# A change to a kernel

A Trainium2 kernel in raw Bass. Each change is traced through the code before it is run; then its result is given, and at the end why.

## The inputs

From the reference program:

~~~python
kernel_name = 'mk_recurrent_d1_jaxref_r4_7fabcd'
_drawn_inputs = setup_inputs
def setup_inputs(seed: int=0):
    np.random.seed(seed)
    _w = jnp.asarray
    def _L0_attn_setup():
        import jax, jax.numpy as jnp
        import numpy as np
        B, S, D = (4, 512, 256)
        SCALE = 1.0 / np.sqrt(D)
        key = jax.random.key(seed)
        k1, k2, k3 = jax.random.split(key, 3)
        x = jax.random.normal(k1, (B, S, D), dtype=jnp.float32)
        bound = 1.0 / np.sqrt(D)
        W_qk = jax.random.uniform(k2, (D, D), minval=-bound, maxval=bound, dtype=jnp.float32)
        W_v = jax.random.uniform(k3, (D, D), minval=-bound, maxval=bound, dtype=jnp.float32)
        alibi_slope = jnp.full((1,), 0.5, dtype=jnp.float32)
        return {'x': x, 'W_qk': W_qk, 'W_v': W_v, 'alibi_slope': alibi_slope}
    _L0_attn_in = _L0_attn_setup()
    def _L0_ffn_setup():
        import math
        import jax, jax.numpy as jnp
        import numpy as np
        B, S, D, F, E = (8, 512, 256, 1024, 8)
        CAPACITY_FACTOR = 1.0
        key = jax.random.key(seed)
        k1, k2, k3, k4 = jax.random.split(key, 4)
        x = jax.random.normal(k1, (B, S, D), dtype=jnp.float32)
        Wr = jax.random.normal(k2, (D, E), dtype=jnp.float32) * (1.0 / math.sqrt(D))
        W1 = jax.random.normal(k3, (E, D, F), dtype=jnp.float32) * (1.0 / math.sqrt(D))
        W2 = jax.random.normal(k4, (E, F, D), dtype=jnp.float32) * (1.0 / math.sqrt(F))
        return {'x': x, 'Wr': Wr, 'W1': W1, 'W2': W2}
    _L0_ffn_in = _L0_ffn_setup()
    _d = {'L0_attn_x': _L0_attn_in['x'], 'L0_attn_W_qk': _L0_attn_in['W_qk'], 'L0_attn_W_v': _L0_attn_in['W_v'], 'L0_attn_alibi_slope': _L0_attn_in['alibi_slope'], 'L0_ffn_Wr': _L0_ffn_in['Wr'], 'L0_ffn_W1': _L0_ffn_in['W1'], 'L0_ffn_W2': _L0_ffn_in['W2']}
    _x0 = _d['L0_attn_x']
    _d['L0_attn_x'] = jax.random.normal(jax.random.fold_in(jax.random.key(seed), 1), (2, 2048, 256), dtype=_x0.dtype)
    del _x0
    return _d
def setup_inputs(seed=0):
    import zlib
    import numpy as np
    out = dict(_drawn_inputs(seed))
    spreads = {}
    factors = {'L0_attn_W_qk': 3.262}
    for name, (base, spread) in spreads.items():
        noise = np.random.default_rng([zlib.crc32(name.encode()), seed]).standard_normal(out[name].shape)
        drawn = base * np.exp(spread * noise) if base else spread * noise
        out[name] = jnp.asarray(drawn.astype(out[name].dtype))
    for name, factor in factors.items():
        out[name] = (out[name] * factor).astype(out[name].dtype)
    return out
~~~

## The kernel

This version passes the check below. Parts that the changes do not touch are left out, as marked.

~~~python
from contextlib import ExitStack
import concourse.bass as bass
from concourse import mybir
P = 128
B, S, D = 2, 2048, 256
E, F = 8, 1024
T = B * S
CAP = T // E
KD = D // P
NT = S // P
TILES = B * NT
GT = 4
GTOK = GT * P
NG = NT // GT
GROUPS = B * NG
NF = F // P
SJ = CAP // P
ROW = D + 8
# ... lines 19 to 22 left out
PIECES = WCOLS // PIECE
X_UP = 2.0 ** 2
ACC_DOWN = 2.0 ** -8 / X_UP
W_TOP = 14
E_TOP = 4
UNDO = 2.0 ** 8
SM_SCALE = 2.0 ** -4
P_UP = 2.0 ** 14
VCOLS = D + 2
EPS = 1e-5
HALVED = 6
PICK, SPLIT, QRY, VAL = -2, -1, 0, KD
RANK = HALVED
UNITS = HALVED + 1
LATE = GROUPS - 1
REST = TILES - GT
HB = 4
NX = 3
# ... lines 41 to 44 left out
F16 = mybir.dt.float16
I32 = mybir.dt.int32
# ... lines 47 to 62 left out
def layer_kernel(nc, x, w_qk, w_v, slope, w_r, w_e, out, slots, rows, tops, gates):
    with ExitStack() as ctx:
        def sb(name, shape, dt=F32):
            return ctx.enter_context(nc.sbuf_tensor(name, shape, dt))
        def sem(name):
            return ctx.enter_context(nc.semaphore(name))
# ... lines 69 to 75 stand in the diff
        wqk_h = sb("wqk_h", [P, KD, D], F16)
        wqk_l = sb("wqk_l", [P, KD, D], F16)
        wvr_h = sb("wvr_h", [P, KD, D + E], F16)
        wvr_l = sb("wvr_l", [P, KD, D + E], F16)
# ... lines 80 to 82 left out
        small_exp = sb("small_exp", [P, 3])
        small_up = sb("small_up", [P, 3])
        small_dn = sb("small_dn", [P, 3])
        score_mul = sb("score_mul", [P, 1])
        bias_mul = sb("bias_mul", [P, 1])
        value_mul = sb("value_mul", [P, 1])
        logit_mul = sb("logit_mul", [P, 1])
        empty = sb("empty", [P, ROW])
        xg = [sb(f"xg{k}", [P, GT, D]) for k in range(2)]
        so = [sb(f"so{k}", [P, GT, D]) for k in range(2)]
        xn = sb("xn", [P, GT, D])
# ... lines 94 to 96 left out
        halves = [xnr[k][:, :, 0:D].bitcast(F16) for k in range(NX)]
        xn_h = [halves[k][:, :, 0:D] for k in range(NX)]
        xn_l = [halves[k][:, :, D:2 * D] for k in range(NX)]
        note = [xnr[k][:, :, D:ROW] for k in range(NX)]
        stats = sb("stats", [P, GT, 6])
        mv = [sb(f"mv{k}", [P, GT, 2]) for k in range(2)]
        var = [sb(f"var{k}", [P, GT]) for k in range(2)]
        power = sb("power", [P, GT])
        rec = sb("rec", [P, GT])
        sq = sb("sq", [P, GT])
        sqv = sb("sqv", [P, GT])
        newton = sb("newton", [P, GT])
        rstd = [sb(f"rstd{k}", [P, GT]) for k in range(2)]
        xT = sb("xT", [P, NG + 1, GT, 2 * KD, P], F16)
# ... lines 111 to 162 left out
        hid_h = sb("hid_h", [P, HB, CAP], F16)
        hid_l = sb("hid_l", [P, HB, CAP], F16)
        gate = sb("gate", [P, SJ, D])
# ... lines 166 to 176 stand in the diff
        small_in = sem("small_in")
        slope_in = sem("slope_in")
# ... lines 179 to 182 left out
        slots_out = [sem(f"slots_out{k}") for k in range(NX)]
# ... lines 184 to 188 left out
        xT_in = [sem(f"xT_in{k}") for k in range(NX)]
# ... lines 190 to 193 left out
        consts_made = sem("consts_made")
        small_maxed = sem("small_maxed")
        small_turned = sem("small_turned")
# ... lines 197 to 203 stand in the diff
        values_ready = sem("values_ready")
        ready = sem("ready")
        bias_raw = sem("bias_raw")
        pool_step = sem("pool_step")
        dve_step = sem("dve_step")
        var_made = sem("var_made")
# ... lines 210 to 217 stand in the diff
        aux_read = sem("aux_read")
# ... lines 219 to 225 stand in the diff
        prob_set = sem("prob_set")
        slot_made = sem("slot_made")
# ... lines 228 to 319 left out
        def share(tiles, t, c):
            at = [q for q in range(2 * PIECES) if tiles[q] == t]
# ... lines 322 to 332 stand in the diff
            eng.sem_inc(passed, 1)
        @block.sync
        def _(sp):
            sp.dma_start(wsmall[:, 0], w_qk.rearrange("(k p) n -> p k n", p=P)).then_inc(small_in, 16)
            sp.dma_start(wsmall[:, 2, :, 0:E], w_r.rearrange("(k p) n -> p k n", p=P)).then_inc(small_in, 16)
            sp.dma_start(slope_c[:, :], slope.rearrange("(o n) -> o n", o=1).partition_broadcast(P)
                         ).then_inc(slope_in, 16)
# ... lines 340 to 344 left out
            def turn(g):
                at = key_slot(g // NG, g % NG)
# ... lines 347 to 354 stand in the diff
                sp.dma_start(out_g[g], xg[k][:, :, :]).then_inc(out_first[k], 16)
# ... lines 356 to 364 stand in the diff
            def group_s(g):
                sp.wait_ge(s_made, g * GT + GT)
                sp.dma_start(rows_g[g][:, :, D:2 * D], so[g % 2][:, :, :]).then_inc(rows_s[g % 2], 16)
# ... lines 368 to 377 left out
                sp.dma_start(wraw[k][:, :, :], w_k[e]).then_inc(w_in[k], 16)
            sp.wait_ge(small_in, 48)
# ... lines 380 to 389 stand in the diff
                    if g:
                        group_s(g - 1)
# ... lines 392 to 402 left out
                if t == FIRST_ROWS:
                    for k in range(NX):
                        sp.wait_ge(slots_out[k], len(range(k, GROUPS, NX)) * GT * 16)
# ... lines 406 to 414 left out
            for e in range(E):
                if e + 3 < E:
                    next_weights(e + 3)
# ... lines 418 to 424 stand in the diff
                if j < 2:
                    sp.wait_ge(mixed_pool, j + 1)
                else:
                    sp.wait_ge(mixed_dve, j - 1)
                sp.dma_start(out_g[LATE][:, j, :], last_s[:, j, :]).then_inc(out_last, 16)
            sp.wait_ge(out_last, GT * 16)
        @block.gpsimd
        def _(pool):
            g_ = nc.gpsimd
            count = [0]
            def step(ins):
                count[0] += 1
                ins.then_inc(pool_step, 1)
            def settle():
                pool.wait_ge(pool_step, count[0])
            step(g_.memset(empty[:, :], 0.0))
            settle()
            g_.memset(empty[:, D + TCOL:D + TCOL + 1], NOWHERE).then_inc(consts_made, 1)
            step(g_.memset(ident[:, :], 0.0))
            step(g_.memset(ones[:, :], 1.0))
            step(g_.memset(power[:, :], -0.5))
# ... lines 446 to 453 stand in the diff
                    allow_small_or_imprecise_dtypes=True).then_inc(consts_made, 1)
            g_.iota(taken[:, :], pattern=[[CAP, E]], base=0, channel_multiplier=0,
                    allow_small_or_imprecise_dtypes=True).then_inc(consts_made, 1)
            g_.iota(token[:, :], pattern=[[P, GT]], base=0, channel_multiplier=1,
                    allow_small_or_imprecise_dtypes=True).then_inc(consts_made, 1)
            for k in range(NX):
                g_.memset(note[k], 0.0).then_inc(consts_made, 1)
# ... lines 461 to 485 stand in the diff
                last.then_inc(xn_made, 1)
            def route(g):
                pool.wait_ge(aux_read, unit_no(g, RANK) + 1)
                step(g_.tensor_tensor(place[:, :, :], counts[:, 0:GT, :],
                                      taken[:, :].unsqueeze(1).to_broadcast([P, GT, E]), ALU.add))
# ... lines 491 to 500 left out
                step(g_.tensor_scalar(far[:, :], slot[:, :], -NOWHERE, None, ALU.add))
                step(g_.tensor_tensor(room[:, :], slot[:, :], limit[:, :], ALU.subtract))
                settle()
                step(g_.tensor_scalar(keep[:, :], room[:, :], 0.0, None, ALU.is_lt))
                settle()
# ... lines 506 to 521 stand in the diff
            pool.sem_inc(put_over, 1)
            for g in range(GROUPS):
                k = g % NX
# ... lines 525 to 531 stand in the diff
                settle()
                step(g_.tensor_scalar(token[:, :], token[:, :], float(GTOK), None, ALU.add))
# ... lines 534 to 566 left out
            def expert(e, k):
                for j in range(SJ):
# ... lines 569 to 571 left out
                    g_.tensor_tensor(b[:, D:2 * D], gate[:, j, :], b[:, D:2 * D], ALU.mult).then_inc(gated, 1)
# ... lines 573 to 594 left out
            for j in range(2):
                pool.wait_ge(s_made, REST + j + 1)
                g_.tensor_tensor(last_s[:, j, :], last_s[:, j, :], last_g[:, j, :], ALU.mult).then_inc(last_product, 1)
                pool.wait_ge(last_product, j + 1)
                g_.tensor_tensor(last_s[:, j, :], last_s[:, j, :], last_in[:, j, :], ALU.add).then_inc(mixed_pool, 1)
# ... lines 600 to 602 left out
        def _(dve):
            v = nc.vector
            count = [0]
            def step(ins):
                count[0] += 1
                ins.then_inc(dve_step, 1)
                dve.wait_ge(dve_step, count[0])
            def norm_stats(g, tiles):
                k = g % 2
                if 0 in tiles:
                    dve.wait_ge(x_in[k], (g // 2 + 1) * 16)
                for j in tiles:
                    last = v.bn_stats(stats[:, j, :], xg[k][:, j, :])
                if tiles:
# ... lines 617 to 625 stand in the diff
                v.tensor_scalar(var[g % 2][:, :], mv[g % 2][:, :, 1], EPS, None, ALU.add).then_inc(var_made, 1)
# ... lines 627 to 657 stand in the diff
            v.tensor_reduce(small_max[:, 2:3], wsmall[:, 2, :, 0:E], AX.XY, ALU.max, apply_absolute_value=True
                            ).then_inc(small_maxed, 1)
            def scales(top, exp, up, dn, bits=W_TOP):
                step(v.tensor_scalar(exp, top, 2.0 ** -100, None, ALU.max))
                step(v.tensor_scalar(exp.bitcast(I32), exp.bitcast(I32), 0x7F800000, None, ALU.bitwise_and))
# ... lines 663 to 681 stand in the diff
                dve.wait_ge(small_hi, 1)
                v.scalar_tensor_tensor(wqk_l[:, :, :], wsmall[:, 0], small_up[:, 0:1], wqk_h[:, :, :],
                                       ALU.mult, ALU.subtract).then_inc(ready, 1)
            def value_weights():
# ... lines 686 to 688 left out
                for k in range(KD):
                    dve.wait_ge(small_hi, 3 + k)
                    last = v.scalar_tensor_tensor(wvr_l[:, k, 0:D], tr_ps[k][:, 0:D], small_up[:, 1:2],
                                                  wvr_h[:, k, 0:D], ALU.mult, ALU.subtract)
                last.then_inc(values_ready, 1)
            def unit(g, n):
                if n == SPLIT:
                    split(g)
                    return
                if n == PICK:
                    choose(g)
                    return
                u = unit_no(g, n)
                a, at = aux[u % 2], key_slot(g // NG, g % NG)
                if g == 1 and n < VAL:
                    norm_stats(2, range(2 * n, 2 * n + 2))
                if n < HALVED:
                    dve.wait_ge(hi_made, half_no(g, n) + 1)
                if n < VAL:
                    v.scalar_tensor_tensor(qT_l[g % 2][:, n - QRY, :], a[:, :], ACC_DOWN, qT_h[g % 2][:, n - QRY, :],
                                           ALU.mult, ALU.subtract).then_inc(aux_read, 1)
                    if (g, n) == (1, VAL - 1):
                        norm_var(2)
                elif n < RANK:
                    j = n - VAL
                    v.scalar_tensor_tensor(v_l[:, at, j, :], a[:, 0:D], ACC_DOWN, v_h[:, at, j, 0:D],
                                           ALU.mult, ALU.subtract).then_inc(aux_read, 1)
                else:
                    dve.wait_ge(aux_full, u + 1)
                    v.tensor_copy(counts[:, :, :], a[:, 0:(GT + 1) * E].rearrange("p (j e) -> p j e", e=E)
                                  ).then_inc(aux_read, 1)
# ... lines 720 to 736 left out
            def score(t, c):
                n, w, k = chunk_no(t, c), chunk_blocks(t, c) * P, t % 2
                lo = S - P - t % NT * P + c * GTOK
                dve.wait_ge(score_full, n + 1)
                if (t, c) == (GT, 0):
                    dve.wait_ge(bias_rest, 1)
                last = v.tensor_tensor_reduce(sc[:, k, c * GTOK:c * GTOK + w], score_bank(t, n)[:, 0:w],
                                              bias[:, lo:lo + w], score_mul[:, 0:1], 3e38, ALU.add, ALU.min,
                                              cmin[:, k, c:c + 1])
                last.then_inc(score_read, 1)
                if c == chunks(t) - 1:
                    dve.wait_ge(score_read, n + 1)
                    if c:
                        v.tensor_reduce(rmin[:, k:k + 1], cmin[:, k, 0:c + 1], AX.X, ALU.min
                                        ).then_inc(least_made, 1)
                    else:
                        dve.sem_inc(least_made, 1)
            def low(t, c):
                n, w = chunk_no(t, c), chunk_blocks(t, c) * P
                cols = slice(c * GTOK, c * GTOK + w)
# ... lines 757 to 759 left out
            def finish(t):
# ... lines 761 to 763 left out
                if t >= REST + 2:
# ... lines 765 to 769 left out
                    v.tensor_tensor(last_s[:, j, :], last_s[:, j, :], last_in[:, j, :], ALU.add).then_inc(mixed_dve, 1)
# ... lines 771 to 773 left out
                v.tensor_scalar(so[g % 2][:, t % GT, :], pv_ps[k][:, 0:D], rinv[:, k:k + 1], value_mul[:, 0:1],
                                ALU.mult, ALU.mult).then_inc(s_made, 1)
            def largest(buf, q):
                m, cols = piece(q)
# ... lines 778 to 786 left out
            def scale(e, k):
# ... lines 788 to 796 left out
            def split_low(buf, e, k, q):
                m, cols = piece(q)
                dve.wait_ge(w_hi, e * 2 * PIECES + q + 1)
                v.scalar_tensor_tensor(w_l[k][:, m, cols], buf[:, m, cols], wup[k][:, m:m + 1], w_h[k][:, m, cols],
                                       ALU.mult, ALU.subtract).then_inc(w_lo, 1)
            def take_rows(e):
# ... lines 803 to 807 left out
                v.tensor_scalar(pk[k][:, :], enote[k][:, :, PCOL], ymul[k][:, 0:1], None, ALU.mult)
                v.tensor_scalar(get_idx[k][:, :], enote[k][:, :, TCOL], float(REST * P - 1), None, ALU.min)
                v.tensor_copy(put_idx[k][:, :], enote[k][:, :, TCOL]).then_inc(idx_made, 1)
            def hidden(m, f):
# ... lines 812 to 834 stand in the diff
                for c in steps(t):
                    if c < coming(t) and not ahead_of_low(t, c):
                        score(t + 1, c)
# ... lines 838 to 903 left out
        def _(act):
            a_ = nc.scalar
            act.dma_start(wsmall[:, 1], w_v.rearrange("(k p) n -> p k n", p=P)).then_inc(small_in, 16)
            act.dma_start(xg[0][:, :, :], x_g[0]).then_inc(x_in[0], 16)
            act.wait_ge(small_in, 48)
            act.dma_start(xg[1][:, :, :], x_g[1]).then_inc(x_in[1], 16)
            act.wait_ge(consts_made, 1)
            act.dma_start(slots.rearrange("(k p) r -> p k r", p=P),
                          empty[:, :].unsqueeze(1).to_broadcast([P, T // P, ROW])).then_inc(slots_empty, 16)
            def split(g):
# ... lines 914 to 928 stand in the diff
            def unit(g, n):
                if n == RANK:
                    return
                if n == SPLIT:
                    split(g)
                    return
                u = unit_no(g, n)
                a, at = aux[u % 2], key_slot(g // NG, g % NG)
                act.wait_ge(aux_full, u + 1)
                if n < VAL:
                    a_.activation(qT_h[g % 2][:, n - QRY, :], a[:, :], ACT.Copy, scale=ACC_DOWN).then_inc(hi_made, 1)
                else:
                    if g >= 2 and n == VAL:
                        act.wait_ge(below_made, g - 1)
                    a_.activation(logits[:, g % 2, n - VAL, :], a[:, D:D + E], ACT.Copy, scale=logit_mul[:, 0:1]
                                  ).then_inc(logits_made, 1)
                    a_.activation(v_h[:, at, n - VAL, 0:D], a[:, 0:D], ACT.Copy, scale=ACC_DOWN).then_inc(hi_made, 1)
            def probs(t, cs):
                k = t % 2
                act.wait_ge(least_made, t + 1)
                for c in cs:
                    cols = slice(c * GTOK, c * GTOK + chunk_blocks(t, c) * P)
# ... lines 951 to 957 left out
            def split_high(buf, e, k, q):
                m, cols = piece(q)
                act.wait_ge(w_scaled, e + 1)
                a_.activation(w_h[k][:, m, cols], buf[:, m, cols], ACT.Copy, scale=wup[k][:, m:m + 1]
                              ).then_inc(w_hi, 1)
            def hidden(m, f):
# ... lines 964 to 994 stand in the diff
                for c in steps(t):
                    if c < chunks(t):
# ... lines 997 to 1014 left out
            act.wait_ge(consts_made, 1)
# ... lines 1016 to 1018 left out
            def expert(e):
# ... lines 1020 to 1035 left out
                for j in range(SJ):
                    act.wait_ge(y_full, e * (SJ // 2) + j // 2 + 1)
                    act.wait_ge(done_made, e * SJ + SJ)
                    a_.activation(gate[:, j, :], y_ps[k][j], ACT.Silu, scale=pk[k][:, j:j + 1]).then_inc(gate_made, 1)
# ... lines 1040 to 1044 left out
        def _(pe):
            def product(ps, a_h, a_l, b_h, b_l, first, last, shared=False):
                pe.matmul(ps, a_h, b_h, start=first, stop=False, skip_group_check=shared)
                pe.matmul(ps, a_h, b_l, start=False, stop=False, skip_group_check=shared)
                return pe.matmul(ps, a_l, b_h, start=False, stop=last, skip_group_check=shared)
            def unit(g, n):
                if n < QRY:
                    return
                u = unit_no(g, n)
                a, at = aux[u % 2], key_slot(g // NG, g % NG)
                if u >= 2:
# ... lines 1056 to 1072 stand in the diff
                    j = n - VAL
                    for d in range(KD):
                        last = product(a[:, 0:D + E], xT[:, at, j, d, :], xT[:, at, j, KD + d, :],
                                       wvr_h[:, d, :], wvr_l[:, d, :], d == 0, d == KD - 1)
                else:
                    pe.wait_ge(chosen_made, g + 1)
                    pe.matmul(a[:, 0:GT * E], before[:, :], chosen[:, :, :], start=True, stop=False,
                              skip_group_check=True)
                    for j in range(GT - 1):
                        pe.matmul(a[:, (j + 1) * E:GT * E], ones[:, :],
                                  chosen[:, j:j + 1, :].to_broadcast([P, GT - 1 - j, E]),
                                  start=False, stop=False, skip_group_check=True)
                    for j in range(GT):
                        last = pe.matmul(a[:, GT * E:GT * E + E], ones[:, :], chosen[:, j, :], start=False,
                                         stop=j == GT - 1, skip_group_check=True)
                last.then_inc(aux_full, 1)
            def score(t, c):
                n, m, w, g = chunk_no(t, c), chunk_blocks(t, c), chunk_blocks(t, c) * P, t // GT
                at = key_slot(t // NT, c)
                if c == 0 and t % GT == 0:
                    pe.wait_ge(aux_read, unit_no(g, VAL - 1) + 1)
                if n >= 2:
                    pe.wait_ge(score_read, n - 1)
                rows_ = slice(t % GT * P, (t % GT + 1) * P)
                for d in range(KD):
                    last = product(score_bank(t, n)[:, 0:w], qT_h[g % 2][:, d, rows_], qT_l[g % 2][:, d, rows_],
                                   xT[:, at, 0:m, d, :], xT[:, at, 0:m, KD + d, :], d == 0, d == KD - 1)
                last.then_inc(score_full, 1)
# ... lines 1101 to 1109 left out
            def values(t, c):
                n, at = chunk_no(t, c), key_slot(t // NT, c)
                pe.wait_ge(pT_lo, n + 1)
                if c == chunks(t) - 1:
                    pe.wait_ge(aux_read, unit_no(t // GT, VAL + t % GT) + 1)
# ... lines 1115 to 1126 left out
            def up(e, f, k, first=False):
# ... lines 1128 to 1132 left out
                for d in range(KD):
                    cols = slice(d * F + f * P, d * F + (f + 1) * P)
# ... lines 1135 to 1137 left out
            def down(e, f, k, tiles=range(SJ)):
# ... lines 1139 to 1142 left out
                cols = slice(f * D, (f + 1) * D)
# ... lines 1144 to 1149 left out
            def warm_up(n):
                for _ in range(n):
                    pe.matmul(sc_ps[0][:, :], ones[:, :], before[:, :].unsqueeze(1).to_broadcast([P, 4, P]),
# ... lines 1153 to 1166 stand in the diff
                for j in range(KD):
                    last = pe.transpose(tr_ps[k][:, j * P:(j + 1) * P], wsmall[:, 1, j, k * P:(k + 1) * P], ident[:, :])
                last.then_inc(wv_turned, 1)
            pe.wait_ge(small_maxed, 1)
            pe.transpose(small_turn, small_max[:, :], ident[:, :]).then_inc(small_turned, 1)
# ... lines 1172 to 1189 stand in the diff
                for c in steps(t):
                    if c < coming(t):
                        score(t + 1, c)
# ... lines 1193 to 1206 left out
            def expert(e):
                k, o, more = e % 2, 1 - e % 2, e + 1 < E
                for f in range(NF):
# ... lines 1210 to 1220 left out
                    if more and e and f == 1:
                        pe.wait_ge(w_repeated, e)
                        pe.wait_ge(w_scaled, e + 1)
                        pe.transpose(w_back, wrep[:, :], ident[0:2, 0:2]).then_inc(w_told, 1)
                    if e + 2 < E and f == NF - 1:
# ... lines 1226 to 1228 left out
                        pe.transpose(w_turn, wmax[:, :], ident[:, :]).then_inc(w_turned, 1)
# ... lines 1230 to 1266 left out
~~~

## The check

Each version is built for the chip and then run in the instruction-level simulator with its race detector on. The run must end, and the outputs must be finite and agree with the reference within bounds. A version can fail by a data race, a semaphore race, a deadlock, NaN or inf, wrong values, a read of memory that it has not written, or a refusal by the build. The simulator fills memory that was never written with NaN and refuses most reads of bytes that still belong to an earlier tile. The race detector takes semaphore waits and drains, with what follows from them, as order. Queue order serves between TensorE's matmuls and transposes, except in the row-tile case below; on another engine it does not order a compute instruction's write after an earlier compute instruction's read, whatever the distance. It also counts as data races, when nothing orders them, two engines on one PSUM bank and 32-partition quadrant, reads included; two matmuls from different row tiles of one tiling mode into one bank and quadrant; and two Pool instructions in which different Q7 cores both read or both write the same 16 partitions, the cores being counted from each operand's start partition. A wait on an engine's compute instruction covers its earlier compute instructions. Most reads of SBUF or PSUM bytes last written under another tensor's name are refused, padding included.

## Change 1, to the kernel above

~~~diff
--- before.py
+++ after.py
@@ -69,7 +69,6 @@
         ident = sb("ident", [P, P])
         before = sb("before", [P, P], F16)
         ones = sb("ones", [P, P], F16)
-        ident_h = sb("ident_h", [P, P], F16)
         ranks = sb("ranks", [P, GT, E])
         bias = sb("bias", [P, S])
         slope_c = sb("slope_c", [P, 1])
@@ -166,11 +165,15 @@
         wall = gate.rearrange("p j d -> p (j d)")[:, 0:2 * P]
         back = [[backs[:, j, :] for j in range(SJ)],
                 [xg[j // 2].rearrange("p g d -> p (g d)")[:, j % 2 * 2 * D:(j % 2 + 1) * 2 * D] for j in range(SJ)]]
-        warm = sb("warm", [P, 4])
+        warm = sb("warm", [P, 5])
+        root = sb("root", [P, GT])
+        seed = [sb(f"seed{k}", [P, GT]) for k in range(2)]
+        seed_sq = sb("seed_sq", [P, GT])
+        seed_sqv = sb("seed_sqv", [P, GT])
         bank = [ctx.enter_context(nc.psum_tensor(f"bank{k}", [P, 512], F32)) for k in range(8)]
         sc_ps, tr_ps, pv_ps, aux = bank[0:2], bank[2:4], bank[4:6], bank[6:8]
         small_turn, small_back = bank[1][0:3, 0:P], bank[6][:, 0:3]
-        x_ps = [pv_ps[h][:, :].bitcast(F16) for h in range(2)]
+        x_ps = pv_ps
         w_turn, w_back = aux[0][0:2, 0:P], aux[1][:, 0:2]
         y_ps = [[bank[2 + 2 * k + j // 2][:, j % 2 * D:(j % 2 + 1) * D] for j in range(SJ)] for k in range(2)]
         x_in = [sem(f"x_in{k}") for k in range(2)]
@@ -197,7 +200,7 @@
         small_repeated = sem("small_repeated")
         small_spread = sem("small_spread")
         wv_turned = sem("wv_turned")
-        bias_made = sem("bias_made")
+        bias_scaled = sem("bias_scaled")
         masked = sem("masked")
         small_scaled = sem("small_scaled")
         small_hi = sem("small_hi")
@@ -210,8 +213,13 @@
         rstd_made = sem("rstd_made")
         xn_made = sem("xn_made")
         x_turned = sem("x_turned")
-        xT_front = sem("xT_front")
-        xT_rear = sem("xT_rear")
+        root_made = sem("root_made")
+        seed_made = sem("seed_made")
+        mean_made = sem("mean_made")
+        square_made = sem("square_made")
+        xT_hi = sem("xT_hi")
+        xT_lo = sem("xT_lo")
+        rows_back = [sem(f"rows_back{k}") for k in range(2)]
         xn_hi = sem("xn_hi")
         xn_lo = sem("xn_lo")
         aux_full = sem("aux_full")
@@ -219,7 +227,6 @@
         hi_made = sem("hi_made")
         logits_made = sem("logits_made")
         bias_rest = sem("bias_rest")
-        xn_rest = sem("xn_rest")
         below_made = sem("below_made")
         lexp_made = sem("lexp_made")
         chosen_made = sem("chosen_made")
@@ -322,11 +329,16 @@
             return [at[k] for k in part(len(at), t, c)]
         def piece(q):
             return q // PIECES, slice(q % PIECES * PIECE, (q % PIECES + 1) * PIECE)
-        def parts(g):
-            step = {0: 1, 1: 2}.get(g, GT)
-            return [slice(j, j + step) for j in range(0, GT, step)]
-        def parts_to(g, j):
-            return {0: j + 1, 1: GT + 1 + j // 2}.get(g, GT + 1 + g)
+        def var_to(g):
+            return 1 if g == 0 else g + 2
+        def tile_rows(g, h):
+            return xT[:, g, 2 * h:2 * h + 2, 0:KD, :], xT[:, g, 2 * h:2 * h + 2, KD:2 * KD, :]
+        def turned_tiles(h):
+            return x_ps[h][:, :].rearrange("p (j k t) -> p j k t", j=2, k=KD)
+        def made_to(g):
+            return g * GT + GT if g < 2 else GT + GT + g - 1
+        def rows_to(g):
+            return g - 1
         def turned_to(g):
             return ((g - 2) // NX + 1) * GT * 16
         def apart(eng):
@@ -347,8 +359,13 @@
                 if g > NG:
                     sp.wait_ge(score_full, chunk_no(NT, 0))
                 for j in range(GT):
-                    sp.wait_ge(xn_lo, parts_to(g, j))
+                    sp.wait_ge(xn_lo, rows_to(g))
                     sp.dma_start_transpose(xT[:, at, j, :, :], halves[g % NX][:, j, :]).then_inc(xT_in[g % NX], 16)
+            def rows_of(g):
+                sp.wait_ge(xT_lo, 2 * g + 2)
+                for j in range(GT):
+                    sp.dma_start_transpose(halves[g][:, j, :].rearrange("p (b d) -> p b d", d=P),
+                                           xT[:, g, j, :, :].rearrange("p b t -> p (b t)")).then_inc(rows_back[g], 16)
             def group_out(g):
                 k, n = g % 2, (g // 2 + 1) * 16
                 sp.wait_ge(x_in[k], n)
@@ -356,9 +373,7 @@
                 sp.dma_start(rows_g[g][:, :, 0:D], xg[k][:, :, :]).then_inc(rows_x[k], 16)
             def group_in(g):
                 k, n = g % 2, (g // 2 + 1) * 16
-                sp.wait_ge(xn_made, parts_to(g, GT - 1))
-                if g == 1:
-                    sp.wait_ge(xn_rest, 1)
+                sp.wait_ge(xn_made, made_to(g))
                 sp.wait_ge(out_first[k], n)
                 sp.wait_ge(rows_x[k], n)
                 sp.dma_start(xg[k][:, :, :], x_g[g + 2]).then_inc(x_in[k], 16)
@@ -380,10 +395,13 @@
             group_out(0)
             group_in(0)
             sp.dma_start(raw[:, :, :], w_k[0]).then_inc(w_in[1], 16)
+            rows_of(0)
             for t in range(REST):
                 g = t // GT
                 if t % GT == 0 and g + 1 < LATE and g + 1 != NG + 1:
                     group_out(g + 1)
+                if t == 1:
+                    rows_of(1)
                 if t % GT == 1:
                     if g + 1 <= NG:
                         group_in(g + 1)
@@ -418,7 +436,7 @@
                 if e + 2 < E:
                     next_rows(e + 2)
                 if e == E - 2:
-                    sp.wait_ge(xn_lo, parts_to(LATE, GT - 1))
+                    sp.wait_ge(xn_lo, rows_to(LATE))
                     sp.dma_start(last_in[:, :, :], x_g[LATE]).then_inc(last_x, 16)
                 gates_out(e)
             for j in range(GT):
@@ -446,8 +464,6 @@
             settle()
             g_.affine_select(out=ident[:, :], in_=ident[:, :], compare_op=ALU.not_equal, fill=1.0, base=0,
                              pattern=[[-1, P]], channel_multiplier=1).then_inc(consts_made, 1)
-            g_.affine_select(out=ident_h[:, :], in_=ones[:, :], compare_op=ALU.is_equal, fill=0.0, base=0,
-                             pattern=[[-1, P]], channel_multiplier=1).then_inc(consts_made, 1)
             g_.affine_select(out=before[:, :], in_=ones[:, :], compare_op=ALU.is_gt, fill=0.0, base=0,
                              pattern=[[1, P]], channel_multiplier=-1).then_inc(consts_made, 1)
             g_.iota(ranks[:, :, :], pattern=[[0, GT], [-1, E]], base=E, channel_multiplier=0,
@@ -461,25 +477,29 @@
             g_.memset(v_h[:, :, :, D:D + 1], 1.0).then_inc(consts_made, 1)
             g_.iota(bias[:, :], pattern=[[1, S]], base=P - S, channel_multiplier=-1,
                     allow_small_or_imprecise_dtypes=True).then_inc(bias_raw, 1)
-            def inverse(g):
+            def refined(g, near):
                 k = g % 2
-                pool.wait_ge(var_made, g + 1)
-                if g:
-                    pool.wait_ge(rstd_made, g)
-                step(g_.tensor_tensor(rec[:, :], var[k][:, :], power[:, :], ALU.pow))
-                settle()
-                step(g_.tensor_tensor(sq[:, :], rec[:, :], rec[:, :], ALU.mult))
+                step(g_.tensor_tensor(sq[:, :], near[:, :], near[:, :], ALU.mult))
                 settle()
                 step(g_.tensor_tensor(sqv[:, :], sq[:, :], var[k][:, :], ALU.mult))
                 settle()
                 step(g_.tensor_scalar(newton[:, :], sqv[:, :], -0.5, 1.5, ALU.mult, ALU.add))
                 settle()
-                g_.tensor_tensor(rstd[k][:, :], newton[:, :], rec[:, :], ALU.mult).then_inc(rstd_made, 1)
+                g_.tensor_tensor(rstd[k][:, :], newton[:, :], near[:, :], ALU.mult).then_inc(rstd_made, 1)
+            def inverse(g):
+                pool.wait_ge(var_made, var_to(g))
+                pool.wait_ge(rstd_made, g)
+                step(g_.tensor_tensor(rec[:, :], var[g % 2][:, :], power[:, :], ALU.pow))
+                settle()
+                refined(g, rec)
             def slope_bias(cols):
                 return g_.tensor_scalar(bias[:, cols], bias[:, cols], bias_mul[:, 0:1], 1.0, ALU.mult, ALU.mult)
             def normed(g):
                 pool.wait_ge(rstd_made, g + 1)
-                pool.wait_ge(xn_lo, parts_to(g - 1, GT - 1))
+                if g == 2:
+                    pool.wait_ge(x_turned, 4)
+                else:
+                    pool.wait_ge(xn_lo, rows_to(g - 1))
                 for j in range(GT):
                     last = g_.tensor_scalar(xn[:, j, :], xg[g % 2][:, j, :], mv[g % 2][:, j, 0:1],
                                             rstd[g % 2][:, j:j + 1], ALU.subtract, ALU.mult)
@@ -506,16 +526,15 @@
                 step(g_.tensor_tensor(kept[:, :], far[:, :], keep[:, :], ALU.mult))
                 settle()
                 g_.tensor_scalar(slot_idx[g % NX][:, :], kept[:, :], NOWHERE, None, ALU.add).then_inc(slot_made, 1)
-            inverse(0)
-            pool.wait_ge(bias_made, 1)
+            pool.wait_ge(bias_raw, 1)
+            pool.wait_ge(bias_scaled, 1)
+            step(slope_bias(slice(S - GTOK, S)))
+            settle()
             g_.affine_select(out=bias[:, S - P:S], in_=bias[:, S - P:S], compare_op=ALU.is_ge, fill=-3e38,
                              base=0, pattern=[[-1, P]], channel_multiplier=1).then_inc(masked, 1)
-            inverse(1)
-            pool.wait_ge(rstd_made, 2)
-            pool.wait_ge(xn_lo, parts_to(0, GT - 1))
-            g_.tensor_scalar(xn[:, GT - 1, :], xg[1][:, GT - 1, :], mv[1][:, GT - 1, 0:1], rstd[1][:, GT - 1:GT],
-                             ALU.subtract, ALU.mult).then_inc(xn_rest, 1)
-            pool.wait_ge(xn_lo, parts_to(1, GT - 1))
+            pool.wait_ge(seed_made, 1)
+            refined(1, seed[1])
+            pool.wait_ge(xT_lo, 4)
             slope_bias(slice(0, S - GTOK)).then_inc(bias_rest, 1)
             pool.sem_inc(gate_made, 2 * SJ)
             pool.sem_inc(done_made, SJ)
@@ -525,7 +544,10 @@
                 for n in ([g + 2] if g < NG else [NG + 2, NG + 3] if g == NG else []):
                     inverse(n)
                     normed(n)
-                pool.wait_ge(xn_lo, parts_to(g, GT - 1))
+                if g < 2:
+                    pool.wait_ge(rows_back[g], GT * 16)
+                else:
+                    pool.wait_ge(xn_lo, rows_to(g))
                 if g >= NX:
                     pool.wait_ge(slots_out[k], g // NX * GT * 16)
                 step(g_.tensor_copy(note[k][:, :, TCOL], token[:, :]))
@@ -617,9 +639,7 @@
                     step(last)
             def norm_var(g):
                 if g >= 2:
-                    dve.wait_ge(xn_made, parts_to(g - 2, GT - 1))
-                    if g == 3:
-                        dve.wait_ge(xn_rest, 1)
+                    dve.wait_ge(xn_made, made_to(g - 2))
                 for j in range(GT):
                     last = v.bn_aggr(mv[g % 2][:, j, :], stats[:, j, :])
                 step(last)
@@ -627,31 +647,22 @@
             def normed(g, j):
                 dve.wait_ge(rstd_made, g + 1)
                 if g:
-                    dve.wait_ge(xn_hi, parts_to(g - 1, GT - 1))
-                k = g % 2
-                last = v.tensor_scalar(xn[:, j, :], xg[k][:, j, :], mv[k][:, j, 0:1], rstd[k][:, j:j + 1],
-                                       ALU.subtract, ALU.mult)
-                if g == 0 or j:
-                    last.then_inc(xn_made, 1)
+                    dve.wait_ge(x_turned, j // 2 + 1)
+                v.tensor_scalar(xn[:, j, :], xg[g][:, j, :], mv[g][:, j, 0:1], rstd[g][:, j:j + 1],
+                                ALU.subtract, ALU.mult).then_inc(xn_made, 1)
             def split(g):
                 k = g % NX
                 if g >= NX:
                     dve.wait_ge(slots_out[k], g // NX * GT * 16)
-                    if g - NX < 2:
-                        dve.wait_ge(x_turned, (g - NX) * 2 + 2)
-                    else:
+                    if g - NX >= 2:
                         dve.wait_ge(xT_in[k], turned_to(g - NX))
-                for j in parts(g):
-                    if g == 1 and j.start:
-                        dve.wait_ge(masked, 1)
-                        score(0, 0)
-                    dve.wait_ge(xn_hi, parts_to(g, j.start))
-                    v.scalar_tensor_tensor(xn_l[k][:, j, :], xn[:, j, :], X_UP, xn_h[k][:, j, :],
-                                           ALU.mult, ALU.subtract).then_inc(xn_lo, 1)
-            def rear(g):
-                dve.wait_ge(x_turned, 2 * g + 2)
-                v.tensor_copy(xT[:, g, 2:4, :, :].rearrange("p j k t -> p (j k t)"), x_ps[1][:, :]
-                              ).then_inc(xT_rear, 1)
+                dve.wait_ge(xn_hi, rows_to(g))
+                v.scalar_tensor_tensor(xn_l[k][:, :, :], xn[:, :, :], X_UP, xn_h[k][:, :, :],
+                                       ALU.mult, ALU.subtract).then_inc(xn_lo, 1)
+            def turned_low(g, h):
+                dve.wait_ge(xT_hi, 2 * g + h + 1)
+                hi, lo = tile_rows(g, h)
+                v.scalar_tensor_tensor(lo, turned_tiles(h), X_UP, hi, ALU.mult, ALU.subtract).then_inc(xT_lo, 1)
             dve.wait_ge(small_in, 48)
             v.tensor_reduce(small_max[:, 0:1], wsmall[:, 0], AX.XY, ALU.max, apply_absolute_value=True)
             v.tensor_reduce(small_max[:, 1:2], wsmall[:, 1], AX.XY, ALU.max, apply_absolute_value=True)
@@ -663,19 +674,32 @@
                 step(v.tensor_scalar(up.bitcast(I32), exp.bitcast(I32), float((2 * 127 + bits) << 23), -1.0,
                                      ALU.subtract, ALU.mult))
                 step(v.tensor_scalar(dn.bitcast(I32), exp.bitcast(I32), float(bits << 23), None, ALU.subtract))
+            def started(ins):
+                count[0] += 1
+                ins.then_inc(dve_step, 1)
+                return count[0]
             norm_stats(0, range(GT))
             norm_var(0)
-            dve.wait_ge(consts_made, 8 + NX)
+            dve.wait_ge(consts_made, 7 + NX)
             dve.wait_ge(small_turned, 1)
             step(v.tensor_reduce(small_row[:, :], small_turn, AX.X, ALU.max))
             v.tensor_copy(small_rep[:, :], small_row[:, 0:1].to_broadcast([3, P])).then_inc(small_repeated, 1)
-            norm_stats(1, range(1))
+            dve.wait_ge(root_made, 1)
+            step(v.reciprocal(seed[0][:, :], root[:, :]))
+            near = started(v.scalar_tensor_tensor(seed_sq[:, :], seed[0][:, :], -0.5, seed[0][:, :], ALU.mult, ALU.mult))
             dve.wait_ge(small_spread, 1)
-            scales(small_back, small_exp[:, :], small_up[:, :], small_dn[:, :])
-            dve.wait_ge(slope_in, 16)
-            v.tensor_scalar(bias_mul[:, :], small_up[:, 0:1], slope_c[:, 0:1], X_UP / (SM_SCALE * UNDO),
-                            ALU.mult, ALU.mult).then_inc(small_scaled, 1)
-            norm_stats(1, range(1, 2))
+            top = started(v.tensor_scalar(small_exp[:, :], small_back, 2.0 ** -100, None, ALU.max))
+            dve.wait_ge(dve_step, near)
+            near = started(v.tensor_tensor(seed_sqv[:, :], seed_sq[:, :], var[0][:, :], ALU.mult))
+            dve.wait_ge(dve_step, top)
+            top = started(v.tensor_scalar(small_exp.bitcast(I32)[:, :], small_exp.bitcast(I32)[:, :], 0x7F800000, None,
+                                          ALU.bitwise_and))
+            dve.wait_ge(dve_step, near)
+            v.scalar_tensor_tensor(rstd[0][:, :], seed_sqv[:, :], 1.5, seed[0][:, :], ALU.add, ALU.mult
+                                   ).then_inc(rstd_made, 1)
+            dve.wait_ge(dve_step, top)
+            v.tensor_scalar(small_up.bitcast(I32)[:, :], small_exp.bitcast(I32)[:, :],
+                            float((2 * 127 + W_TOP) << 23), -1.0, ALU.subtract, ALU.mult).then_inc(small_scaled, 1)
             for j in range(GT):
                 normed(0, j)
             def query_weights():
@@ -812,23 +836,38 @@
                 dve.wait_ge(h_hi, m + 1)
                 v.scalar_tensor_tensor(hid_l[:, f % HB, :], sc_ps[f % 2][:, :], 0.0, hid_h[:, f % HB, :],
                                        ALU.max, ALU.subtract).then_inc(h_lo, 1)
-            split(0)
             query_weights()
-            rear(0)
-            norm_stats(1, range(2, GT))
-            norm_var(1)
+            turned_low(0, 0)
+            turned_low(0, 1)
+            dve.wait_ge(small_scaled, 1)
+            dve.wait_ge(slope_in, 16)
+            v.tensor_scalar(bias_mul[:, :], small_up[:, 0:1], slope_c[:, 0:1], X_UP / (SM_SCALE * UNDO),
+                            ALU.mult, ALU.mult).then_inc(bias_scaled, 1)
+            norm_stats(1, range(2))
+            for j in range(2):
+                last = v.bn_aggr(mv[1][:, j, :], stats[:, j, :])
+            step(last)
+            v.tensor_scalar(var[1][:, 0:2], mv[1][:, 0:2, 1], EPS, None, ALU.add).then_inc(var_made, 1)
+            dve.wait_ge(square_made, GT - 2)
+            v.tensor_scalar(var[1][:, 2:GT], mv[1][:, 2:GT, 1], 1.0 / D, EPS, ALU.mult, ALU.add).then_inc(var_made, 1)
+            step(v.tensor_scalar(small_dn.bitcast(I32)[:, :], small_exp.bitcast(I32)[:, :], float(W_TOP << 23), None,
+                                 ALU.subtract))
             v.tensor_scalar(score_mul[:, :], small_dn[:, 0:1], -SM_SCALE * UNDO / X_UP, None, ALU.mult)
             v.tensor_scalar(value_mul[:, :], small_dn[:, 1:2], UNDO, None, ALU.mult)
             step(v.tensor_scalar(logit_mul[:, :], small_dn[:, 2:3], 1.0 / X_UP, None, ALU.mult))
             value_weights()
+            dve.wait_ge(root_made, 2)
+            v.reciprocal(seed[1][:, :], root[:, :]).then_inc(seed_made, 1)
             unit(0, QRY)
+            for j in range(GT):
+                normed(1, j)
             unit(0, QRY + 1)
-            for j in range(GT - 1):
-                normed(1, j)
-            split(1)
             unit(0, VAL)
+            turned_low(1, 0)
+            dve.wait_ge(masked, 1)
+            score(0, 0)
             unit(0, VAL + 1)
-            rear(1)
+            turned_low(1, 1)
             for n in range(VAL + 2, RANK):
                 unit(0, n)
             def tile(t):
@@ -914,15 +953,10 @@
                 k = g % NX
                 if g >= NX:
                     act.wait_ge(slots_out[k], g // NX * GT * 16)
-                    if g - NX < 2:
-                        act.wait_ge(x_turned, (g - NX) * 2 + 2)
-                    else:
+                    if g - NX >= 2:
                         act.wait_ge(xT_in[k], turned_to(g - NX))
-                for j in parts(g):
-                    act.wait_ge(xn_made, parts_to(g, j.start))
-                    if g == 1 and j.stop == GT:
-                        act.wait_ge(xn_rest, 1)
-                    a_.activation(xn_h[k][:, j, :], xn[:, j, :], ACT.Copy, scale=X_UP).then_inc(xn_hi, 1)
+                act.wait_ge(xn_made, made_to(g))
+                a_.activation(xn_h[k][:, :, :], xn[:, :, :], ACT.Copy, scale=X_UP).then_inc(xn_hi, 1)
             def chance(g):
                 act.wait_ge(below_made, g + 1)
                 a_.activation(lexp[:, :, :], below[:, :, :], ACT.Exp).then_inc(lexp_made, 1)
@@ -964,31 +998,47 @@
                 act.wait_ge(h_full, m + 1)
                 a_.activation(hid_h[:, f % HB, :], sc_ps[f % 2][:, :], ACT.Relu).then_inc(h_hi, 1)
             def small_highs():
-                front(0)
                 a_.activation(wvr_h[:, :, D:D + E], wsmall[:, 2, :, 0:E], ACT.Copy, scale=small_up[:, 2:3]
                               ).then_inc(small_hi, 1)
                 for k in range(KD):
                     act.wait_ge(wv_turned, k + 1)
                     a_.activation(wvr_h[:, k, 0:D], tr_ps[k][:, 0:D], ACT.Copy, scale=small_up[:, 1:2]
                                   ).then_inc(small_hi, 1)
-            def front(g):
-                act.wait_ge(x_turned, 2 * g + 1)
-                a_.activation(xT[:, g, 0:2, :, :].rearrange("p j k t -> p (j k t)"), x_ps[0][:, :], ACT.Copy
-                              ).then_inc(xT_front, 1)
+            def turned_high(g, h):
+                act.wait_ge(x_turned, 2 * g + h + 1)
+                hi, _ = tile_rows(g, h)
+                a_.activation(hi, turned_tiles(h), ACT.Copy, scale=X_UP).then_inc(xT_hi, 1)
+            def roots(g):
+                act.wait_ge(var_made, var_to(g))
+                a_.activation(root[:, :], var[g][:, :], ACT.Sqrt).then_inc(root_made, 1)
+            def mean(j):
+                act.wait_ge(x_in[1], 16)
+                a_.activation(so[0][:, j, :], xg[1][:, j, :], ACT.Copy, scale=1.0 / D, accum_out=mv[1][:, j, 0:1]
+                              ).then_inc(mean_made, 1)
+            def square(j):
+                act.wait_ge(mean_made, j - 1)
+                a_.activation(so[1][:, j, :], xg[1][:, j, :], ACT.Square, bias=mv[1][:, j, 0:1], scale=-1.0,
+                              accum_out=mv[1][:, j, 1:2]).then_inc(square_made, 1)
+            a_.activation(warm[:, 4:5], empty[:, 0:1], ACT.Sqrt)
+            roots(0)
+            mean(2)
+            square(2)
             act.wait_ge(small_scaled, 1)
             a_.activation(wqk_h[:, :, :], wsmall[:, 0], ACT.Copy, scale=small_up[:, 0:1]).then_inc(small_hi, 1)
-            split(0)
-            act.wait_ge(bias_raw, 1)
-            a_.activation(bias[:, S - GTOK:S], bias[:, S - GTOK:S], ACT.Copy, scale=bias_mul[:, 0:1]
-                          ).then_inc(bias_made, 1)
+            mean(3)
+            turned_high(0, 0)
+            turned_high(0, 1)
+            square(3)
             small_highs()
+            roots(1)
             unit(0, QRY)
             unit(0, QRY + 1)
+            a_.activation(warm[:, 4:5], empty[:, 0:1], ACT.Exp)
             unit(0, VAL)
-            split(1)
+            turned_high(1, 0)
             unit(0, VAL + 1)
+            turned_high(1, 1)
             probs(0, range(1))
-            front(1)
             for n in range(VAL + 2, RANK):
                 unit(0, n)
             def tile(t):
@@ -1056,17 +1106,19 @@
                     pe.wait_ge(aux_read, u - 1)
                 if n == (VAL if g == LATE else QRY):
                     if g < 2:
-                        pe.wait_ge(xT_front, g + 1)
-                        pe.wait_ge(xT_rear, g + 1)
+                        pe.wait_ge(xT_lo, 2 * g + 2 if g else 1)
                     else:
                         pe.wait_ge(xT_in[g % NX], turned_to(g))
                     if g == 0:
                         pe.wait_ge(ready, 1)
                 if n < VAL:
                     cols = slice((n - QRY) * P, (n - QRY + 1) * P)
-                    for d in range(KD):
-                        last = product(a[:, :], wqk_h[:, d, cols], wqk_l[:, d, cols],
-                                       xT[:, at, :, d, :], xT[:, at, :, KD + d, :], d == 0, d == KD - 1)
+                    for j in [slice(0, 2), slice(2, GT)] if g == 0 else [slice(0, GT)]:
+                        if g == 0 and j.start:
+                            pe.wait_ge(xT_lo, 2)
+                        for d in range(KD):
+                            last = product(a[:, j.start * P:j.stop * P], wqk_h[:, d, cols], wqk_l[:, d, cols],
+                                           xT[:, at, j, d, :], xT[:, at, j, KD + d, :], d == 0, d == KD - 1, True)
                 elif n < RANK:
                     if u == VAL:
                         pe.wait_ge(values_ready, 1)
@@ -1153,14 +1205,14 @@
                               start=True, stop=True)
             def turn_x(g, h):
                 if g:
-                    pe.wait_ge(xT_rear if h else xT_front, 1)
-                for j in range(2 * h, 2 * h + 2):
-                    pe.wait_ge(xn_lo, parts_to(g, j))
-                    for b in range(2 * KD):
-                        at = (j % 2 * 2 * KD + b) * P
-                        last = pe.transpose(x_ps[h][:, at:at + P], halves[g][:, j, b * P:(b + 1) * P], ident_h[:, :])
+                    pe.wait_ge(xT_lo, h + 1)
+                for j in range(2):
+                    pe.wait_ge(xn_made, g * GT + 2 * h + j + 1)
+                    for d in range(KD):
+                        at = (j * KD + d) * P
+                        last = pe.transpose(x_ps[h][:, at:at + P], xn[:, 2 * h + j, d * P:(d + 1) * P], ident[:, :])
                 last.then_inc(x_turned, 1)
-            pe.wait_ge(consts_made, 8 + NX)
+            pe.wait_ge(consts_made, 7 + NX)
             warm_up(8)
             pe.wait_ge(small_in, 48)
             for k in range(KD):
@@ -1172,18 +1224,17 @@
             warm_up(2)
             pe.wait_ge(small_repeated, 1)
             pe.transpose(small_back, small_rep[:, :], ident[0:3, 0:3]).then_inc(small_spread, 1)
-            warm_up(6)
-            pe.wait_ge(xn_made, 1)
-            warm_up(4)
+            warm_up(3)
             turn_x(0, 0)
             turn_x(0, 1)
+            warm_up(4)
             unit(0, QRY)
             unit(0, QRY + 1)
             unit(0, VAL)
-            score(0, 0)
-            unit(0, VAL + 1)
             turn_x(1, 0)
             turn_x(1, 1)
+            unit(0, VAL + 1)
+            score(0, 0)
             unit(0, VAL + 2)
             unit(0, VAL + 3)
             def tile(t):
~~~

### Trace

1. Hunks in order.
 - Buffers: `ident_h` (256 B) goes. `root`, `seed`, `seed_sq`, `seed_sqv` (80 B) come, and `warm` grows by 4 B. `x_ps` becomes fp32 banks 4 and 5.
 - Semaphores: `bias_made`, `xT_front`, `xT_rear`, `xn_rest` go. `bias_scaled`, `root_made`, `seed_made`, `mean_made`, `square_made`, `xT_hi`, `xT_lo`, `rows_back` come.
 - Helpers: `parts`/`parts_to` are replaced by `var_to`, `made_to`, `rows_to`, `tile_rows`, `turned_tiles`.
 - SP: `rows_of(0)` and `rows_of(1)` transpose `xT` back into `halves`. The waits of `turn`, `group_in` and `last_in` are renumbered.
 - Pool: the `ident_h` select goes, `refined` is split from `inverse`, the near bias is scaled here, and the route loop waits on `rows_back`.
 - DVE: rstd[0] comes from root, reciprocal and Newton. Scales are interleaved, `turned_low` is new, group 1 statistics are half bn_stats and half from ACT, and the start is reordered.
 - ACT: `roots`, `mean`, `square` and `turned_high` come, and `front` goes.
 - PE: fp32 transposes of `xn`, query product of group 0 in two column halves, `score(0, 0)` moved later.

2. `consts_made`: the increments are empty 1, ident 2, before 3, ranks 4, taken 5, token 6, three notes, and `v_h` 1, which gives 7 + NX. Both waits say 7 + NX. The first increment follows a `settle()` over `empty`, so ACT's `empty[:, 0:1]` reads after `wait_ge(consts_made, 1)` see written bytes.

3. `x_ps`: each half holds 2 tiles × KD 2 × 128 = 512 fp32, exactly one bank. `xn` and `ident` are both fp32, and so is the output. ACT reads bank 4 or 5 after `x_turned` 2g+h+1. DVE reads it after `xT_hi` 2g+h+1, so the two engines never share the bank. PE rewrites bank 4 after `xT_lo` 1 and bank 5 after `xT_lo` 2, and each of those follows both reads. The DVE operation has one PSUM input and one SBUF input, with three free dimensions (2, 2, 128). Its result is 4·xn − hi, the same split as before. This closes.

4. `xn` reuse. `normed(1, j)` on DVE waits for `x_turned` j//2+1: 1, 1, 2, 2. Those are the turns of tiles 0-1 and 2-3, the only readers of group 0. Pool's `normed(2)` waits for `x_turned` 4, the last reader of group 1. `normed(3)` waits for `xn_lo` rows_to(2) = 1. The first `split` to run is `split(2)`, and its single increment is that 1. `made_to` gives 4, 8, 9, 10, matching four increments per DVE group and one per Pool group.

5. `var_made`: norm_var(0) gives 1, the two halves of var[1] give 2 and 3, and norm_var(2) gives 4. `var_to` returns 1, 3, 4, 5. Only after `square_made` ≥ 2 does DVE read `mv[1][:, 2:4, 1]`, and the ACT writes of both means precede that. The arithmetic is mean = Σ x/D, then Σ(mean − x)², then 1/D and EPS, which equals the old population variance.
 The `so` scratch is next written by DVE in `finish`. DVE has already passed `square_made` 2, and that covers ACT's earlier means as well. `group_in(1)` reloads `xg[1]` after `xn_made` 8, which DVE reaches only after `square_made`, so ACT's reads are finished.

6. Could `rstd_made` ≥ 1 be met by Pool's increment? Pool reaches `refined(1)` through `seed_made` 1, which DVE raises after rstd[0]. The order is fixed. The formula is seed·(1.5 − 0.5·seed²·var), with −0.5 folded into `seed_sq`. That is one Newton step, which repairs the Sqrt table error. The chain waits on `near` before every dependent read and on `top` before each reuse of `small_exp`. `roots(1)` overwrites `root` after `var_made` 3, later than DVE's reciprocal of it. The second write of `warm[:, 4:5]` follows `small_scaled`. DVE raised that after `root_made` 1, and `root_made` covers the first write.

7. Scales. `small_scaled` now means `small_up` only. ACT's first uses read `small_up`. DVE makes `bias_mul` after it, and only then raises `bias_scaled`, which Pool awaits. `small_dn` is stepped before `score_mul`, `value_mul` and `logit_mul`. The first DVE score comes later, and `logit_mul` is first used in ACT's `unit(0, VAL)`, reached through `values_ready`, which DVE raises after that step. The near bias is `S - GTOK:S`: scaled, settled, then masked. Tiles 0-3 need lo from S−128 down to S−512, all inside it. Tile 4 waits for `bias_rest`.

8. `rows_of`. The forward form is xT[d, b, t] = halves[t, b·128 + d]. The reverse reads xT[d, b·128 + t] and writes [t, b, d], so hi blocks 0-1 and lo blocks 2-3 return to their places. The wait `xT_lo` 2g+2 covers hi and lo of both halves. Four DMAs × 16 = 64 matches `GT * 16` in Pool. Dtype is 2-byte, destination SBUF, 128 partitions, queue SP. The Trainium skill, in DMA: Bandwidth & Descriptors, warns that two transposing streams corrupt each other; every transpose printed is issued from SP, one stream. It also asks for 32-byte alignment. The allocation of `xnr` is left out, so its base is not settled here.

9. Later overwriting of `halves[0]`: `split(3)` on ACT and DVE waits for `slots_out[0]` 64. Pool's scatter, which raises it, follows `rows_back[0]` 64. Later overwriting of `xT` slots read by `rows_of`: `turn(5)` waits for `xn_lo` 4, and DVE and ACT had passed `slots_out[1]` in `split(4)`, so the DMA read is complete.

10. Query product in halves. Columns 0:256 are finished with start and stop before columns 256:512 start. By the Trainium skill's PSUM — Partial Sum Buffer, the second start clears bits over the whole bank but not data. Nothing accumulates on the first half afterwards, so its values remain. Bank 6 also held `small_back`. DVE read it before `ready`, which PE awaits before the product.

11. Is there a cycle at the start?
 - PE: QRY, QRY+1, VAL (aux_read 1), turn(1,0), turn(1,1), VAL+1 (aux_read 2), score(0,0), VAL+2 (aux_read 3), VAL+3 (aux_read 4).
 - DVE: unit QRY, normed(1) (rstd_made 2, x_turned 2), QRY+1, VAL, turned_low(1,0), masked, score, VAL+1, turned_low(1,1). PE reaches its score without needing anything DVE does after its own score.
 - ACT: VAL, turned_high(1,0), VAL+1, turned_high(1,1), probs(0). ACT's `roots(1)` waits for `var_made` 3, which needs only `square(3)` and `turned_high(0, 1)`, both earlier on ACT.
 - Pool: `bias_scaled`, masked, `seed_made`, `xT_lo` 4, none of which depends on its later work. SP's `rows_of(0)` waits for `xT_lo` 2, produced without SP's later work.
 No cycle appears.

12. Weighing. Counts, banks and reuses close. The riskiest new access is the transposed write into `halves[g]`, closed by `pool.wait_ge(rows_back[g], GT * 16)` and, for the next writer, by `slots_out`. Left over are the base alignment of `xnr`, the builder's handling of `small_exp.bitcast(I32)[:, :]` on a tensor, and tiny rounding shifts in the routing. None is shown to fail, so the forecast is a pass.

Verdict before the run: it passes the check (chance of passing: 80 in 100).

### Result

The version passed the check. It also gave the right result on a Trainium2 chip.

## Why change 1 passed

A near version failed with a data race:

~~~text
RaceCondition: Single-core race (core 0)
READ(bias) without proper synchronization with prior op WRITE(bias) which is Pool instruction #20, but this READ is only synchronized with Pool instructions through #19.
Prior Instruction I-277 :  PL Iota out=[dt.float32@bias_set:[[2048, 128], [1, 2048]]] pattern=[[1, 2048]] base=-1920 channel_multiplier=-1  update:S[bias_raw]++1
[cut]
~~~

From that version to this one:

~~~diff
--- before.py
+++ after.py
@@ -527,4 +527,5 @@
                 settle()
                 g_.tensor_scalar(slot_idx[g % NX][:, :], kept[:, :], NOWHERE, None, ALU.add).then_inc(slot_made, 1)
+            pool.wait_ge(bias_raw, 1)
             pool.wait_ge(bias_scaled, 1)
             step(slope_bias(slice(S - GTOK, S)))
~~~

The change moves the near-bias scaling from ACT to Pool. In the old kernel ACT ran it behind `act.wait_ge(bias_raw, 1)`, and Pool touched `bias` again only after `bias_made`. Now Pool writes `bias` with the iota that increments `bias_raw`, and Pool itself reads it in `step(slope_bias(slice(S - GTOK, S)))`.

The line that keeps this right is `pool.wait_ge(bias_raw, 1)`. `bias_scaled` cannot replace it. DVE raises it after `dve.wait_ge(consts_made, 7 + NX)`, whose last increment is the `v_h` memset issued just before the iota.

The near version lacks only that wait. Its message names the iota as Pool instruction #20 and says the read is synchronized only through #19. That fits an order reaching Pool through `consts_made` and `bias_scaled`, which stops one instruction short. The reader is likely the near `slope_bias`.

The deciding rule comes from the message and the stated check: waits count as order, and Pool's queue does not order this read after this write. The later `slope_bias(slice(0, S - GTOK))` is covered by the same wait.

On a chip the missing wait is not run. Both operands start at partition 0, so each core would read what it wrote itself. The Trainium skill's GPSIMD page warns about different cores.

The trace in hindsight. The forecast was right, but the trace missed the place the near version breaks. Step 7 followed the near bias as "scaled, settled, then masked" and never asked what orders the iota's write before the scaling. Step 11's list of Pool's waits also leaves out `bias_raw`.

False: step 11, `var_made` 3 "needs only `square(3)` and `turned_high(0, 1)`". DVE reaches it also behind `small_hi` 1 in `query_weights()` and `slope_in` 16. The first is earlier on ACT and the second is a DMA, so there is still no cycle.

Step 9 rested on `key_slot`, which is left out, and step 8 left the base of `xnr` open. The passing runs settle the doubts about alignment, `small_exp.bitcast(I32)[:, :]` and routing for this input.

To carry over. When an in-place step moves onto the engine that produced its input, check that the wait on the producer's own semaphore moved with it. Of the waiting engine's own instructions, a semaphore returned from another engine covers only those that the other engine's waits had covered, which may stop just before the producer.
